# A change to a kernel

A Trainium2 kernel in raw Bass. Each change is traced through the code before it is run; then its result is given, and at the end why.

## The inputs

From the reference program:

~~~python
kernel_name = 'mk_metaformer_d4_conv_nchw256_r4_b13ede'
~~~

The reference program's inputs, by name, type and shape:

~~~text
x: float32 [4, 64, 16, 16]
L0_conv_fc_w: float32 [64, 64]
L0_conv_fc_b: float32 [64]
L0_conv_dist_w: float32 [16, 64]
L0_conv_bn_gamma: float32 [64]
L0_conv_bn_beta: float32 [64]
L0_ffn_router_w: float32 [8, 64]
L0_ffn_w1: float32 [8, 682, 64]
L0_ffn_w2: float32 [8, 64, 682]
L0_ffn_w3: float32 [8, 682, 64]
L1_conv_Wq: float32 [64, 64]
L1_conv_Wk: float32 [16, 64]
L1_conv_Wv: float32 [16, 64]
L1_conv_gamma_q: float32 [64]
L1_conv_beta_q: float32 [64]
L1_conv_gamma_v: float32 [16]
L1_conv_beta_v: float32 [16]
L1_conv_pos_w: float32 [16, 1, 7, 7]
L1_conv_pos_b: float32 [16]
L1_ffn_Wr: float32 [64, 8]
L1_ffn_br: float32 [8]
L1_ffn_W1: float32 [8, 64, 128]
L1_ffn_b1: float32 [8, 128]
L1_ffn_W2: float32 [8, 128, 64]
L1_ffn_b2: float32 [8, 64]
L1_ffn_gamma: float32 [64]
L1_ffn_beta: float32 [64]
L2_conv_w_qkv: float32 [384, 64, 3, 3]
L2_conv_head_scale: float32 [8]
L2_conv_w_out: float32 [64, 128, 1, 1]
L2_conv_gamma: float32 [64]
L2_conv_beta: float32 [64]
L2_ffn_gate_w: float32 [64, 8]
L2_ffn_gate_b: float32 [8]
L2_ffn_w1: float32 [8, 64, 256]
L2_ffn_b1: float32 [8, 256]
L2_ffn_w2: float32 [8, 256, 64]
L2_ffn_b2: float32 [8, 64]
L3_conv_w_l: float32 [32, 64, 3, 3]
L3_conv_s_l: float32 [32]
L3_conv_o_l: float32 [32]
L3_conv_w_r: float32 [32, 64, 3, 3]
L3_conv_s_r: float32 [32]
L3_conv_o_r: float32 [32]
L3_conv_w_t: float32 [32, 64, 3, 3]
L3_conv_s_t: float32 [32]
L3_conv_o_t: float32 [32]
L3_conv_w_b: float32 [32, 64, 3, 3]
L3_conv_s_b: float32 [32]
L3_conv_o_b: float32 [32]
L3_conv_w2: float32 [64, 32, 3, 3]
L3_conv_s2: float32 [64]
L3_conv_o2: float32 [64]
L3_conv_w1: float32 [64, 64, 1, 1]
L3_conv_s1: float32 [64]
L3_conv_o1: float32 [64]
L3_ffn_W_gat: float32 [64, 16]
L3_ffn_att_src: float32 [4, 4]
L3_ffn_att_dst: float32 [4, 4]
L3_ffn_b_gat: float32 [16]
L3_ffn_ln_gamma: float32 [16]
L3_ffn_ln_beta: float32 [16]
L3_ffn_W1: float32 [4, 64, 128]
L3_ffn_b1: float32 [4, 128]
L3_ffn_W2: float32 [4, 128, 64]
L3_ffn_b2: float32 [4, 64]
L3_ffn_edge_index: int32 [2, 262144]
~~~

## The kernel

This version passes the check below. Parts that the changes do not touch are left out, as marked.

~~~python
from contextlib import ExitStack
import numpy as np
import concourse.bass as bass
from concourse import mybir
F32 = mybir.dt.float32
F32R = mybir.dt.float32r
F16 = mybir.dt.float16
I32 = mybir.dt.int32
ALU = mybir.AluOpType
ACT = mybir.ActivationFunctionType
AX = mybir.AxisListType
P = 128
C = 64
B, HH, WW = 4, 16, 16
N = HH * WW
T = B * N
NB = T // P
HALF = 512
# ... lines 19 to 21 left out
        self.sem, self.n, self.base = sem, 0, 0
# ... lines 23 to 31 left out
class Shared:
    def __init__(self, nc, ctx):
        self.nc, self.ctx, self.sems, self.norms, self.backs, self.pads = nc, ctx, {}, 0, 0, 0
        self.dve_step = Chain(self.sem("dve_step"))
        self.act_step = Chain(self.sem("act_step"))
        sb = lambda name, shape: ctx.enter_context(nc.sbuf_tensor(name, shape, F32))
# ... lines 38 to 41 left out
        self.stat = sb("stat", [P, 4, NB])
        self.XT = sb("XT", [C + 1, T])
        self.Y = sb("Y", [C, T])
        self.Y2 = sb("Y2", [P, HALF])
        self.ident = sb("ident", [P, P])
        self.PS = ctx.enter_context(nc.psum_tensor("PS", [P, 8, HALF], F32))
    def sem(self, name):
        if name not in self.sems:
            self.sems[name] = self.nc.alloc_semaphore(name)
        return self.sems[name]
    def retire(self):
        kept = ("dve_step", "act_step", "norm_", "y_", "padded_zero", "early_", "l3k_")
# ... lines 54 to 56 left out
def over(ap, shape):
    return ap.unsqueeze(2).broadcast_to(shape)
def norm_vector(v, m, eps):
    k = m.norms + 1
    do = lambda ins: m.dve_step(v, ins)
    var, dev, rdev = (m.stat[:, j, :] for j in range(1, 4))
# ... lines 63 to 69 left out
    v.tensor_scalar(var.unsqueeze(2), m.moments[:, :, 7:8], eps, None, ALU.add).then_inc(m.sem("norm_var"), 1)
    do(v.tensor_tensor(m.Xn[:], m.X[:], m.moments[:, :, 6:7].broadcast_to(full), ALU.subtract))
    v.wait_ge(m.sem("norm_dev"), k)
# ... lines 73 to 75 left out
def norm_scalar(a, m):
    k = m.norms + 1
    a.wait_ge(m.sem("norm_var"), k)
    a.activation(m.stat[:, 2, :], m.stat[:, 1, :], ACT.Sqrt).then_inc(m.sem("norm_dev"), 1)
    for h in range(2):
        a.wait_ge(m.sem("norm_turned"), 2 * (k - 1) + h + 1)
        a.copy(m.XT[0:C, h * HALF:(h + 1) * HALF], m.PS[0:C, h, :]).then_inc(m.sem("norm_xt"), 1)
def image_copy(eng, m, padded, b, low):
    src = m.PS[0:C, b // 2, (b % 2) * N:(b % 2 + 1) * N].rearrange("c (h w) -> c h w", h=HH)
    dst = padded[low * C:(low + 1) * C, b, 1 - low:1 - low + HH, 1:1 + WW]
    return eng.copy(dst, src) if b < 2 else eng.tensor_copy(dst, src)
def images_scalar(a, m, padded):
    k = m.norms + 1
    a.wait_ge(m.sem("norm_var"), k)
    a.activation(m.stat[:, 2, :], m.stat[:, 1, :], ACT.Sqrt).then_inc(m.sem("norm_dev"), 1)
    a.wait_ge(m.sem("padded_zero"), m.pads + 1)
    a.wait_ge(m.sem("norm_turned"), 2 * (k - 1) + 1)
    for b in range(2):
        for low in range(2):
            image_copy(a, m, padded, b, low).then_inc(m.sem("norm_first"), 1)
    a.copy(m.XT[0:C, 0:HALF], m.PS[0:C, 0, :]).then_inc(m.sem("norm_xt"), 1)
def images_vector(v, m, padded):
    k = m.norms + 1
    v.wait_ge(m.sem("padded_zero"), m.pads + 1)
    v.wait_ge(m.sem("norm_turned"), 2 * (k - 1) + 2)
    for b in range(2, B):
        for low in range(2):
            image_copy(v, m, padded, b, low).then_inc(m.sem("norm_second"), 1)
    v.tensor_copy(m.XT[0:C, HALF:T], m.PS[0:C, 1, :]).then_inc(m.sem("norm_xt"), 1)
def images_tensor(t, m):
    k = m.norms + 1
    t.wait_ge(m.sem("norm_out"), k)
    for j in range(NB):
        last = t.transpose(m.PS[0:C, j // 4, (j % 4) * P:(j % 4 + 1) * P], m.Xn[:, j, :], m.ident[:])
        if j % 4 == 3:
            last.then_inc(m.sem("norm_turned"), 1)
def image_wait(t, m, h):
    t.wait_ge(m.sem("norm_second" if h else "norm_first"), B * (m.pads + 1))
def turn_tensor(t, m):
    t.wait_ge(m.sem("norm_out"), m.norms + 1)
    for j in range(NB):
        last = t.transpose(m.PS[0:C, j // 4, (j % 4) * P:(j % 4 + 1) * P], m.Xn[:, j, :], m.ident[:])
        if j % 4 == 3:
            last.then_inc(m.sem("norm_turned"), 1)
def norm_tensor(t, m):
    turn_tensor(t, m)
    t.wait_ge(m.sem("norm_xt"), 2 * (m.norms + 1))
def high_scalar(a, m, xs):
    k = m.norms + 1
    a.wait_ge(m.sem("norm_var"), k)
    a.activation(m.stat[:, 2, :], m.stat[:, 1, :], ACT.Sqrt).then_inc(m.sem("norm_dev"), 1)
    for h in range(2):
        a.wait_ge(m.sem("norm_turned"), 2 * (k - 1) + h + 1)
        a.copy(xs[0:C, h * HALF:(h + 1) * HALF], m.PS[0:C, h, :]).then_inc(m.sem("norm_xt"), 1)
def low_vector(v, m, xs, h, sem):
    part = slice(h * HALF, (h + 1) * HALF)
    v.wait_ge(m.sem("norm_xt"), 2 * m.norms + h + 1)
    v.tensor_tensor(xs[C:2 * C, part], m.PS[0:C, h, :], xs[0:C, part], ALU.subtract).then_inc(sem, 1)
def back_tensor(t, m, stacked=False):
    t.wait_ge(m.sem("y_ready"), m.backs + 1)
    if stacked:
        for j in range(NB // 2):
            last = t.transpose(m.PS[:, 7, j * P:(j + 1) * P], m.Y2[:, j * P:(j + 1) * P], m.ident[:])
    else:
        for j in range(NB):
            last = t.transpose(m.PS[:, 7, j * C:(j + 1) * C], m.Y[:, j * P:(j + 1) * P], m.ident[0:C, 0:C])
# ... lines 142 to 151 left out
def batch_stats_vector(v, m, rows, src, stats, agg, eps, gamma, beta, scale, shift, tag):
    do = lambda ins: m.dve_step(v, ins)
    for j, s in enumerate(src):
        do(v.bn_stats(stats[0:rows, j, :], s))
    do(v.bn_aggr(agg[0:rows, 0:2], stats[0:rows, 0:len(src), :]))
# ... lines 157 to 161 left out
    v.tensor_tensor(shift, beta, agg[0:rows, 5:6], ALU.subtract).then_inc(m.sem(tag + "_affine"), 1)
    v.wait_ge(m.sem(tag + "_affine"), 1)
def batch_stats_scalar(a, m, rows, agg, tag):
    a.wait_ge(m.sem(tag + "_var"), 1)
    a.activation(agg[0:rows, 3:4], agg[0:rows, 2:3], ACT.Sqrt).then_inc(m.sem(tag + "_dev"), 1)
def softmax_vector(v, m, p, rows, blocks, mx, tag, k):
# ... lines 168 to 170 left out
    v.tensor_tensor(p, p, over(mx, shape), ALU.subtract).then_inc(m.sem(tag + "_less_max"), 1)
# ... lines 172 to 189 left out
def load_stage(nc, m, w):
    with ExitStack() as ctx:
# ... lines 192 to 195 left out
        def _(sp):
            sp.dma_start(m.ident[:], w["ident"]).then_inc(loaded, 16)
            sp.dma_start(xc[:].rearrange("c (b n) -> c b n", b=B), w["x"]).then_inc(loaded, 16)
            sp.dma_start(m.XT[C:C + 1, :], w["ones"]).then_inc(loaded, 16)
            sp.wait_ge(loaded, 48)
        @block.tensor
        def _(t):
            t.wait_ge(loaded, 48)
            for j in range(NB):
                last = t.transpose(m.PS[:, 0, j * C:(j + 1) * C], xc[:, j * P:(j + 1) * P], m.ident[0:C, 0:C])
# ... lines 206 to 210 left out
EMB, NEAR = 16, 24
FAR2 = float(np.nextafter(np.float32(100.0), np.float32(200.0)))
DIST_ROWS = 64 + EMB
def l0_conv_stage(nc, m, w, ew):
    k = m.norms + 1
    with ExitStack() as ctx:
        sb = lambda name, shape: ctx.enter_context(nc.sbuf_tensor("l0c_" + name, shape, F32))
        dist_w, fc_w, bn = sb("dist_w", [C, EMB]), sb("fc_w", [C + 1, C]), sb("bn", [C, 2])
# ... lines 219 to 228 left out
        S = lambda name: m.sem("l0c_" + name)
# ... lines 230 to 232 left out
        def _(sp):
            sp.dma_start(dist_w[:], w["l0_dist_w"]).then_inc(S("w"), 16)
            sp.dma_start(fc_w[:], w["l0_fc_w"]).then_inc(S("w"), 16)
            sp.dma_start(bn[:], w["l0_bn"]).then_inc(S("w"), 16)
# ... lines 237 to 239 left out
        def _(g):
            ew.ready(g)
            for k, buf in enumerate((left, right)):
# ... lines 243 to 251 left out
        def _(a):
            norm_scalar(a, m)
            for h in range(2):
                half = slice(h * HALF, (h + 1) * HALF)
# ... lines 256 to 258 left out
                a.copy(right[0:EMB, half], m.PS[0:EMB, h, :]).then_inc(S("rows"), 1)
                a.mul(left[0:EMB, half], m.PS[0:EMB, h, :], 2.0).then_inc(S("rows"), 1)
                a.activation(left[32:32 + EMB, half], m.PS[0:EMB, h, :], ACT.Square).then_inc(S("rows"), 1)
                a.activation(right[64:64 + EMB, half], m.PS[0:EMB, h, :], ACT.Square).then_inc(S("rows"), 1)
            a.wait_ge(S("lin"), 1)
            a.copy(lin[:, :, 0:C], m.PS[:, 6, :].rearrange("p (n c) -> p n c", n=NB)).then_inc(S("lin_sb"), 1)
            for b in range(B):
                a.wait_ge(S("inc_turned"), b + 1)
                a.copy(incT[:, 2 * b:2 * b + 2, :], m.PS[:, 2 + b, :].rearrange("p (a n) -> p a n", a=2)).then_inc(S("incT"), 1)
            batch_stats_scalar(a, m, C, agg, "l0c_bn")
            a.activation(agg[:, 7:8], m.ident[0:C, 0:1], ACT.Silu).then_inc(S("table"), 1)
            a.wait_ge(S("rdev"), 1)
            a.activation(aff[:, 0:1], bn[:, 0:1], ACT.Copy, scale=agg[:, 4:5]).then_inc(S("scale"), 1)
# ... lines 272 to 274 left out
            a.activation(aff[:, 1:2], agg[:, 5:6], ACT.Identity, bias=bn[:, 1:2], scale=-1.0).then_inc(S("scale"), 1)
# ... lines 276 to 280 left out
        def _(t):
            norm_tensor(t, m)
            t.wait_ge(S("w"), 48)
            for h in range(2):
                t.matmul(m.PS[0:EMB, h, :], dist_w[:], m.XT[0:C, h * HALF:(h + 1) * HALF], start=True, stop=True).then_inc(S("emb"), 1)
# ... lines 286 to 298 left out
            t.transpose(m.PS[:, 7, 0:P], m.ident[:], m.ident[:]).then_inc(S("eye"), 1)
# ... lines 300 to 337 left out
        def _(v):
# ... lines 339 to 343 left out
            def nearest(b):
# ... lines 345 to 347 left out
                for r in range(NEAR // 8):
                    src = near if r == 0 else work
# ... lines 350 to 404 left out
HP = -(-HID // -(-HID // P))
HT = [(j * HP, min(HP, HID - j * HP)) for j in range(-(-HID // HP))]
RAWS = 2
RING0, HIDS, LAG = 3, 6, 4
class L0Weights:
    def __init__(self, nc, ctx, m):
        sb = lambda name, shape, dt=F32: ctx.enter_context(nc.sbuf_tensor("l0w_" + name, shape, dt))
        self.m = m
        self.hi, self.lo = sb("hi", [2 * C, E0, 2, HID], F32R), sb("lo", [2 * C, E0, 2, HID], F32R)
# ... lines 414 to 417 left out
        sb = lambda name, shape: ctx.enter_context(nc.sbuf_tensor("l0w_" + name, shape, F32))
        self.raw = [sb(f"raw{s}", [2 * C, 2, HID]) for s in range(RAWS)]
        self.w2 = sb("w2", [P, E0, len(HT), C])
    def sem(self, name):
        return self.m.sem("early_" + name)
    def load(self, sp, w):
        S, full, tail = self.sem, HT[:-1], HT[-1]
        sp.wait_ge(S("w2_zero"), 1)
        for e in range(E0):
            if e >= RAWS:
                sp.wait_ge(S("split"), e - RAWS + 1)
            for k, name in enumerate(("l0_w1", "l0_w3")):
                for r in range(2):
                    sp.dma_start(self.raw[e % RAWS][r * C:(r + 1) * C, k, :], w[name][e]).then_inc(S(f"raw{e % RAWS}"), 16)
# ... lines 432 to 440 left out
    def split(self, g):
        S = self.sem
        for e in range(E0):
            raw, hi, lo = self.raw[e % RAWS], self.hi[:, e], self.lo[:, e]
            g.wait_ge(S(f"raw{e % RAWS}"), 64 * (e // RAWS + 1))
            g.tensor_tensor(hi, raw[:], self.zeros[:].unsqueeze(2).broadcast_to([2 * C, 2, HID]), ALU.add).then_inc(S("hi"), 1)
            g.wait_ge(S("hi"), 2 * e + 1)
            g.tensor_tensor(lo, raw[:], hi, ALU.subtract).then_inc(S("split"), 1)
            w2, high, low = self.w2[0:HP, e], self.w2p[0:HP, e, :, 0:C], self.w2p[0:HP, e, :, C:2 * C]
            g.wait_ge(S(f"w2_{e}"), 32)
            g.tensor_tensor(high, w2, self.zeros[0:HP, 0:1].unsqueeze(2).broadcast_to([HP, len(HT), C]), ALU.add).then_inc(S("hi"), 1)
            g.wait_ge(S("hi"), 2 * e + 2)
            g.tensor_tensor(low, w2, high, ALU.subtract).then_inc(S("split2"), 1)
def l0_ffn_stage(nc, m, w, ew):
    with ExitStack() as ctx:
        sb = lambda name, shape, dt=F32: ctx.enter_context(nc.sbuf_tensor("l0f_" + name, shape, dt))
# ... lines 457 to 465 left out
        S = lambda name: m.sem("l0f_" + name)
# ... lines 467 to 483 left out
        def _(g):
            def add(e, h):
                g.wait_ge(S("part"), 2 * e + h + 1)
                if e == 0:
                    g.tensor_tensor(acc[:, h, :], part[:, h, :], ew.zeros[:, 0:1].broadcast_to([P, HALF]), ALU.add).then_inc(S("acc"), 1)
# ... lines 489 to 491 left out
            for q, (e, h, j) in enumerate(steps):
                k = HT[j][1]
                if not by_dve[q]:
# ... lines 495 to 497 left out
                    g.tensor_tensor(hid_lo[0:k, q % HIDS, :], hid[0:k, q % HIDS, :], hid_hi[0:k, q % HIDS, :], ALU.subtract).then_inc(S("low_pool"), 1)
# ... lines 499 to 561 left out
        def _(a):
            norm_scalar(a, m)
            a.wait_ge(m.sem("norm_xt"), 2 * m.norms + 2)
# ... lines 565 to 568 left out
            def high(q):
# ... lines 570 to 595 left out
        def _(v):
# ... lines 597 to 627 left out
            v.tensor_tensor(fold[:], m.ident[:, 0:C], m.ident[:, C:2 * C], ALU.add).then_inc(S("fold"), 1)
            norm_vector(v, m, 1e-5)
            v.wait_ge(S("xs"), 1)
            v.tensor_tensor(xs[C:2 * C, :], m.XT[0:C, :], xs[0:C, :], ALU.subtract).then_inc(S("xs"), 1)
# ... lines 632 to 635 left out
            for r, (kind, at) in enumerate(slots[1:], 1):
# ... lines 637 to 642 left out
                elif kind == "gate":
# ... lines 644 to 651 left out
                    if at == E0 - 1:
                        for h, done in enumerate((S("acc"), m.sem("y_ready"))):
                            v.wait_ge(S("acc"), 2 * (E0 - 1) + h)
                            v.tensor_tensor(acc[:, h, :], acc[:, h, :], part[:, h, :], ALU.add).then_inc(done, 1)
                else:
# ... lines 657 to 662 left out
                    if at and by_dve[at - 1]:
# ... lines 664 to 666 left out
                        v.tensor_tensor(hid_lo[0:kb, b % HIDS, :], hid[0:kb, b % HIDS, :], hid_hi[0:kb, b % HIDS, :], ALU.subtract).then_inc(S("low_dve"), 1)
# ... lines 668 to 674 left out
def l1_conv_stage(nc, m, w):
    with ExitStack() as ctx:
        sb = lambda name, shape, dt=F32: ctx.enter_context(nc.sbuf_tensor("l1c_" + name, shape, dt))
        raw7, raw = sb("raw7", [2 * C, VD]), sb("raw", [2 * C, 7, P])
        hi7, lo7, hi, lo = sb("hi7", [2 * C, VD], F32R), sb("lo7", [2 * C, VD], F32R), sb("hi", [2 * C, 7, P], F32R), sb("lo", [2 * C, 7, P], F32R)
# ... lines 680 to 693 left out
        S = lambda name: m.sem("l1c_" + name)
        rows_of = lambda j: VD if j == 0 else P
        bank = lambda j: 2 + 2 * (j % 3)
# ... lines 697 to 699 left out
        def _(sp):
            for k in range(2):
                half = slice(k * C, (k + 1) * C)
                sp.dma_start(raw7[half], w["l1_wv7"]).then_inc(S("raw7"), 16)
                sp.dma_start(raw[half, 0:2, :], w["l1_wv"]).then_inc(S("raw"), 16)
                sp.dma_start(raw[half, 2:6, :], w["l1_wq"]).then_inc(S("raw"), 16)
                sp.dma_start(raw[half, 6, :], w["l1_wk"]).then_inc(S("raw"), 16)
            for dst, src in ((bn6[:, 0:2, :], "l1_bnv"), (bn6[:, 2:6, :], "l1_bnq"), (bn7[:, 0, :], "l1_bnv7")):
                sp.dma_start(dst, w[src]).then_inc(S("bn"), 16)
            for dst, src in ((pos_w, "l1_pos_w"), (pos_b, "l1_pos_b"), (pick, "l1_pick")):
                sp.dma_start(dst[:], w[src]).then_inc(S("w"), 16)
            sp.wait_ge(S("vimg"), B)
            for r in range(R1):
                sp.dma_start(vrow[r * VD:(r + 1) * VD], vimg[:, :, r:r + HH, :]).then_inc(S("vrow"), 16)
        @block.gpsimd
        def _(g):
# ... lines 716 to 720 left out
            for k, (whole, high, low) in enumerate(((raw7[:], hi7[:], lo7[:]), (raw[:, 0:2, :], hi[:, 0:2, :], lo[:, 0:2, :]))):
                if k == 1:
                    g.wait_ge(S("raw"), 96)
                nothing = zeros[:, 0:1] if k == 0 else zeros[:, 0:1].unsqueeze(2)
                g.tensor_tensor(high, whole, nothing.broadcast_to(whole.shape), ALU.add).then_inc(S("hi"), 1)
                g.wait_ge(S("hi"), k + 1)
                g.tensor_tensor(low, whole, high, ALU.subtract).then_inc(S("split"), 1)
            g.wait_ge(S("high"), 1)
            g.tensor_tensor(lo[:, 2:7, :], raw[:, 2:7, :], hi[:, 2:7, :], ALU.subtract).then_inc(S("split"), 1)
        @block.tensor
        def _(t):
# ... lines 732 to 759 left out
            for j in range(7):
                t.wait_ge(S("split"), 1 if j == 0 else 2 if j < 3 else 3)
                if j == 3:
                    project(0, P, (hi[:, 6, :], lo[:, 6, :])).then_inc(S("key"), 1)
# ... lines 764 to 766 left out
                project(bank(j), rows_of(j), (hi7[:], lo7[:]) if j == 0 else (hi[:, j - 1, :], lo[:, j - 1, :])).then_inc(S("proj"), 1)
# ... lines 768 to 777 left out
        def _(a):
            high_scalar(a, m, xs)
            a.wait_ge(S("raw"), 96)
            a.copy(hi[:, 2:7, :], raw[:, 2:7, :]).then_inc(S("high"), 1)
            def take(j):
                a.wait_ge(S("proj"), j + 1)
                a.copy(proj[:, j - 1, :].rearrange("p (k f) -> p k f", k=2), m.PS[:, bank(j):bank(j) + 2, :]).then_inc(S("taken"), 1)
            def deviations(part, tag):
                a.wait_ge(S(tag + "_var"), 1)
                a.activation(part[:, :, 3:4], part[:, :, 2:3], ACT.Sqrt).then_inc(S(tag + "_dev"), 1)
# ... lines 788 to 823 left out
        def _(v):
# ... lines 825 to 828 left out
            v.wait_ge(S("bn"), 48)
            def statistics(j, agg):
# ... lines 831 to 835 left out
                for h in range(2):
                    src = proj[:, j - 1, h * HALF:(h + 1) * HALF] if j else m.PS[0:rows, bank(0) + h, :]
# ... lines 838 to 840 left out
            def affine(agg, aff, bn, tag):
# ... lines 842 to 847 left out
                v.tensor_tensor(aff[:, :, 1:2], bn[:, :, 1:2], agg[:, :, 5:6], ALU.subtract).then_inc(S(tag + "_affine"), 1)
# ... lines 849 to 884 left out
def l1_ffn_stage(nc, m, w, codes):
    with ExitStack() as ctx:
        sb = lambda name, shape, dt=F32: ctx.enter_context(nc.sbuf_tensor("l1f_" + name, shape, dt))
        wr, br = sb("wr", [C, E1]), sb("br", [B, E1])
        raw, b1 = sb("raw", [2 * C, E1, F1]), sb("b1", [F1, E1])
        hi, lo = sb("hi", [2 * C, E1, F1], F32R), sb("lo", [2 * C, E1, F1], F32R)
# ... lines 891 to 905 left out
        S = lambda name: m.sem("l1f_" + name)
        codes.packing(nc, ctx)
        nw = 8
        bank = lambda j: (2, 3, 1, 7)[j % 4]
# ... lines 910 to 912 left out
        def _(sp):
            for k in range(2):
                sp.dma_start(raw[k * C:(k + 1) * C, :, :], w["l1_w1"]).then_inc(S("raw"), 16)
            for dst, src in ((wr, "l1_wr"), (br, "l1_br"), (b1, "l1_b1"), (w2, "l1_w2"), (b2, "l1_b2"),
                             (lnw, "l1_ln"), (pickb, "pick4"), (ones, "ones4")):
                sp.dma_start(dst[:], w[src]).then_inc(S("w"), 16)
            codes.load(sp, w)
        @block.gpsimd
        def _(g):
# ... lines 922 to 924 left out
            g.wait_ge(S("raw"), 32)
            for k in range(2):
                part = slice(k * E1 // 2, (k + 1) * E1 // 2)
                shape = [2 * C, E1 // 2, F1]
                g.tensor_tensor(hi[:, part, :], raw[:, part, :], zeros[:, 0:1].unsqueeze(2).broadcast_to(shape), ALU.add).then_inc(S("hi"), 1)
                g.wait_ge(S("hi"), k + 1)
                g.tensor_tensor(lo[:, part, :], raw[:, part, :], hi[:, part, :], ALU.subtract).then_inc(S("split"), 1)
        @block.tensor
        def _(t):
            def up(j):
# ... lines 935 to 938 left out
                for part in (hi, lo):
                    last = t.matmul(m.PS[:, bank(j), :], part[:, e, :], xs[:, h * HALF:(h + 1) * HALF], start=(part is hi), stop=(part is lo))
# ... lines 941 to 953 left out
            t.transpose(m.PS[0:E1, 4, 0:B], rt[:, 0, 0:E1], m.ident[0:B, 0:B])
# ... lines 955 to 964 left out
            for j, (h, e) in enumerate(steps):
# ... lines 966 to 972 left out
        def _(a):
            def gelu(j):
                h, e = steps[j]
                a.wait_ge(S("up"), j + 1)
                a.activation(hid[:, j, :], m.PS[:, bank(j), :], ACT.Gelu, bias=b1[:, e:e + 1]).then_inc(S("hid"), 1)
            norm_scalar(a, m)
            a.wait_ge(m.sem("norm_xt"), 2 * m.norms + 2)
            a.copy(xs[0:C, :], m.XT[0:C, :]).then_inc(S("xs"), 1)
# ... lines 981 to 985 left out
            a.copy(gateT[:], m.PS[0:E1, 4, 0:B]).then_inc(S("gateT"), 1)
            a.wait_ge(S("b2g"), 1)
            m.act_step(a, a.copy(b2g[:], m.PS[:, 6, 0:B // 2]))
# ... lines 989 to 995 left out
            a.activation(m.stat[:, 2, :], m.stat[:, 1, :], ACT.Sqrt).then_inc(S("dev"), 1)
        @block.vector
        def _(v):
# ... lines 999 to 1001 left out
            v.wait_ge(m.sem("norm_xt"), 2 * m.norms + 2)
            do(v.tensor_reduce(mean[:], m.XT[0:C, :].rearrange("c (b n) -> c b n", b=B), AX.X, ALU.add))
            v.tensor_scalar(mean[:], mean[:], 1.0 / N, None, ALU.mult).then_inc(S("mean"), 1)
            v.wait_ge(S("xs"), 1)
            v.tensor_tensor(xs[C:2 * C, :], m.XT[0:C, :], xs[0:C, :], ALU.subtract).then_inc(S("xs"), 1)
# ... lines 1007 to 1021 left out
            v.tensor_tensor(rt[:, 0, 0:E1], rt[:, 0, 0:E1], mx[:].broadcast_to([B, E1]), ALU.subtract).then_inc(S("less_top"), 1)
# ... lines 1023 to 1034 left out
            mean8, var8, dev8, rdev8 = (m.stat[:, j, :] for j in range(4))
            full = [P, NB, C]
            turned, view = turned_result(m, True)
            do(v.tensor_tensor(view(R), view(m.Xn), turned, ALU.add))
            do(v.tensor_reduce(mean8, R[:], AX.X, ALU.add))
            do(v.tensor_scalar(mean8, mean8, 1.0 / C, None, ALU.mult))
            do(v.tensor_tensor(R[:], R[:], over(mean8, full), ALU.subtract))
# ... lines 1042 to 1047 left out
            do(v.tensor_tensor(R[:], R[:], lnw[:, 0:1, :].broadcast_to(full), ALU.mult))
            do(v.tensor_tensor(R[:], R[:], lnw[:, 1:2, :].broadcast_to(full), ALU.add))
            do(v.tensor_tensor(m.X[:], m.X[:], R[:], ALU.add))
    m.norms += 1
    m.backs += 1
HEADS2, D2 = 8, 16
INNER2 = HEADS2 * D2
PADH, PADW = HH + 2, WW + 2
TAPS = [(dy, dx) for dy in range(3) for dx in range(3)]
PAIRS = [(dy, dx) for dy in (0, 2) for dx in range(3)]
QUAD = 32
# ... lines 1059 to 1065 stand in the diff
        far = sb("far", [P, HEADS2, 2 * N])
# ... lines 1067 to 1074 stand in the diff
        root, root_hi, root_b = sb("root", [P, 2, T]), sb("root_hi", [P, 2, T], F32R), sb("root_b", [P, 2, T])
# ... lines 1076 to 1081 stand in the diff
        S = lambda name: m.sem("l2c_" + name)
        nw = 6 + 16
        quads = [(p, b) for p in range(2) for b in range(B)]
        n = 2 * len(quads)
        head_of = lambda r, p: 2 * r + p
# ... lines 1087 to 1097 stand in the diff
            for p in range(2):
                for r in range(4):
                    g = head_of(r, p)
                    rows = slice(QUAD * r, QUAD * (r + 1))
                    sp.dma_start(same[:, p, rows], w["head"][:, g, 0:QUAD]).then_inc(S("w"), 16)
# ... lines 1103 to 1123 stand in the diff
                t.wait_ge(S("squares"), x + 1)
                if c >= 2:
                    t.wait_ge(S("root"), c - 1)
                if c == 1:
                    t.wait_ge(S("rz"), 1)
                for h in range(2):
# ... lines 1130 to 1139 stand in the diff
                r, p = g // 2, g % 2
                for j in range(2):
                    last = t.matmul(m.PS[QUAD * r:QUAD * (r + 1), 5, p * N:(p + 1) * N], ones[:], pb[:, g, j * N:(j + 1) * N],
                                    start=(j == 0), stop=(j == 1), tile_position=(0, QUAD * r))
# ... lines 1144 to 1156 stand in the diff
            def sums(u):
                p, b = quads[u // 2]
                t.wait_ge(S("norms"), 3 + p)
                if u:
                    t.wait_ge(S("log"), u)
                else:
                    t.wait_ge(S("root"), 4)
                for z in range(2):
                    for r in (2 * (u % 2), 2 * (u % 2) + 1):
                        rows = slice(QUAD * r, QUAD * r + 4)
                        at = b * N + z * P
                        last = t.matmul(m.PS[:, 4 + r % 2, z * N:(z + 1) * N], norms[0][rows, p, at:at + P], norms[1][rows, p, b * N:(b + 1) * N],
                                        start=True, stop=True, tile_position=(QUAD * r, 0))
                last.then_inc(S("den"), 1)
            def scores(k):
# ... lines 1172 to 1177 left out
                for z in range(2):
                    for r in range(4):
                        rows = slice(QUAD * r, QUAD * (r + 1))
# ... lines 1181 to 1198 left out
            for j in range(NB):
                last = t.transpose(m.PS[:, 6 + j // 4, (j % 4) * P:(j % 4 + 1) * P], vc[:, j * P:(j + 1) * P], m.ident[:])
# ... lines 1201 to 1207 left out
                if k:
                    values(k - 1)
                if 2 * k + 4 < n:
                    sums(2 * k + 4)
            values(len(quads) - 1)
            t.wait_ge(S("log"), n)
            for h in range(2):
                t.wait_ge(S("o"), len(quads) - 2 + 2 * h)
                for p in range(2):
                    last = t.matmul(m.PS[0:C, 4 + h, :], wo[:, p, :], o[:, p, h * HALF:(h + 1) * HALF], start=(p == 0), stop=(p == 1))
                last.then_inc(S("out"), 1)
# ... lines 1219 to 1225 stand in the diff
            for g in range(HEADS2):
                a.activation(pb[:, g], far[:, g], ACT.Exp).then_inc(S("pb"), 1)
            flat = lambda x: x.rearrange("p (k f) -> p k f", k=2)
            a.wait_ge(S("conv"), 2)
            a.activation(flat(k2[:]), m.PS[:, 2:4, :], ACT.Square).then_inc(S("squares"), 1)
            for p in range(2):
                a.activation(flat(kz[:, p, :]), m.PS[:, 2:4, :], ACT.Copy, scale=parity[:, p:p + 1]).then_inc(S("k_done"), 1)
            a.wait_ge(S("ones"), 2)
            def root_of(c):
                x, p = roots[c]
                a.wait_ge(S("sums"), c + 1)
                if c >= 2:
                    a.wait_ge(S("norms"), c - 1)
                a.activation(flat(root[:, c % 2, :]), m.PS[:, root_bank(c):root_bank(c) + 2, :], ACT.Sqrt, bias=smooth[:, 0:1]).then_inc(S("root"), 1)
                a.wait_ge(S("root"), c + 1)
                a.copy(root_hi[:, c % 2, :], root[:, c % 2, :]).then_inc(S("root_hi"), 1)
# ... lines 1242 to 1244 left out
            a.activation(flat(q2[:]), m.PS[:, 0:2, :], ACT.Square).then_inc(S("squares"), 1)
# ... lines 1246 to 1248 left out
            def log(u):
                a.wait_ge(S("den"), u + 1)
                if u >= R:
                    a.wait_ge(S("wgt"), u - R + 1)
                a.activation(den[:, u % R], m.PS[:, 4:6, :], ACT.Ln, bias=smooth[:, 0:1]).then_inc(S("log"), 1)
            def weight(u):
# ... lines 1255 to 1257 left out
                a.activation(wgt[:, u % W], den[:, u % R], ACT.Exp).then_inc(S("wgt"), 1)
# ... lines 1259 to 1262 left out
                if u + 3 < n:
                    log(u + 3)
            batch_stats_scalar(a, m, C, agg, "l2c_bn")
            a.wait_ge(m.sem("l2c_bn_affine"), 1)
            for h in range(2):
                ins = a.activation(m.Y[:, h * HALF:(h + 1) * HALF], m.PS[0:C, 4 + h, :], ACT.Relu, bias=aff[0:C, 1:2], scale=aff[0:C, 0:1])
                ins.then_inc(m.sem("y_ready"), 1) if h else m.act_step(a, ins)
        @block.vector
        def _(v):
            do = lambda ins: m.dve_step(v, ins)
            v.memset(ones[:], 1.0).then_inc(S("ones"), 1)
# ... lines 1274 to 1280 stand in the diff
            do(v.tensor_scalar(hs[:], hs[:], 0.4 - 0.003, 0.003, ALU.mult, ALU.add))
            do(v.tensor_tensor(hs[:], hs[:], hs[:], ALU.mult))
            do(v.tensor_scalar(hs[:], hs[:], -2.0, None, ALU.mult))
            do(v.reciprocal(hs[:], hs[:]))
            for g in range(HEADS2):
                v.tensor_scalar(far[:, g], dis[:], hs[:, g:g + 1], None, ALU.mult).then_inc(S("far"), 1)
            for x in range(2):
                high = (row[:, 0:2], row[:, 0:3:2])[x]
                low = (row[:, 2:4], row[:, 1:4:2])[x]
                do(v.tensor_tensor(sign[:, x, 1:2], low[:, 0:1], low[:, 1:2], ALU.add))
                do(v.tensor_tensor(sign[:, x, 0:1], high[:, 0:1], high[:, 1:2], ALU.add))
                do(v.tensor_tensor(sign[:, x, 0:1], sign[:, x, 0:1], sign[:, x, 1:2], ALU.subtract))
# ... lines 1293 to 1296 left out
            def split_rows(c):
                x, p = roots[c]
                v.wait_ge(S("root"), c + 1)
                if c >= 2:
                    v.wait_ge(S("norms"), c - 1)
                do(v.tensor_scalar(root_b[:, c % 2, :], root[:, c % 2, :], sign[:, x, 1:2], None, ALU.mult))
                v.wait_ge(S("root_hi"), c + 1)
                v.scalar_tensor_tensor(out=norms[x][:, p, :], in0=root_hi[:, c % 2, :], scalar=sign[:, x, 0:1], in1=root_b[:, c % 2, :],
                                       op0=ALU.mult, op1=ALU.add).then_inc(S("norms"), 1)
# ... lines 1306 to 1339 left out
            batch_stats_vector(v, m, C, [m.PS[0:C, 4, :], m.PS[0:C, 5, :]], stats, agg, 1e-5,
                               bn[0:C, 0:1], bn[0:C, 1:2], aff[0:C, 0:1], aff[0:C, 1:2], "l2c_bn")
            back_vector(v, m)
    m.norms += 1
    m.backs += 1
    m.pads += 1
# ... lines 1346 to 1348 left out
def l2_ffn_stage(nc, m, w, codes):
    with ExitStack() as ctx:
        sb = lambda name, shape, dt=F32: ctx.enter_context(nc.sbuf_tensor("l2f_" + name, shape, dt))
        gw = sb("gw", [C + 1, E2])
        raw, w2, b1, b2 = sb("raw", [2 * C, E2, F2]), sb("w2", [P, E2, 2, C]), sb("b1", [P, E2, 2]), sb("b2", [E2, C])
        hi, lo = sb("hi", [2 * C, E2, F2], F32R), sb("lo", [2 * C, E2, F2], F32R)
# ... lines 1355 to 1365 left out
        S = lambda name: m.sem("l2f_" + name)
# ... lines 1367 to 1369 left out
        rows = lambda h: slice(h * C, (h + 1) * C)
        half = lambda h: slice(h * HALF, (h + 1) * HALF)
# ... lines 1372 to 1377 left out
        def _(sp):
            for dst, src in ((gw, "l2_gw"), (b1, "l2_b1")):
                sp.dma_start(dst[:], w[src]).then_inc(S("w_first"), 16)
            for r in range(2):
                sp.dma_start(raw[r * C:(r + 1) * C, :, :], w["l2_w1"]).then_inc(S("raw"), 16)
            for dst, src in ((w2, "l2_w2"), (b2, "l2_b2")):
                sp.dma_start(dst[:], w[src]).then_inc(S("w"), 16)
            sp.dma_start(pick32[:], w["sel16"][0:E2]).then_inc(S("pick32"), 16)
        @block.gpsimd
        def _(g):
# ... lines 1388 to 1391 left out
            for j, x in enumerate((0.0, 10000.0, -10000.0)):
                g.memset(fill[:, j:j + 1], x).then_inc(S("const"), 1)
            g.wait_ge(S("zeros"), 1)
            g.wait_ge(S("raw"), 32)
            for e in range(E2):
                g.tensor_tensor(hi[:, e, :], raw[:, e, :], zeros[:, 0:1].broadcast_to([2 * C, F2]), ALU.add).then_inc(S("hi"), 1)
                g.wait_ge(S("hi"), e + 1)
                g.tensor_tensor(lo[:, e, :], raw[:, e, :], hi[:, e, :], ALU.subtract).then_inc(S("split"), 1)
# ... lines 1400 to 1403 left out
        def _(t):
            norm_tensor(t, m)
            t.wait_ge(S("w_first"), 32)
            for j in range(NB):
                last = t.matmul(m.PS[:, 0, j * E2:(j + 1) * E2], m.XT[:, j * P:(j + 1) * P], gw[:], start=True, stop=True)
            last.then_inc(S("logits"), 1)
            def ups(p):
                for q in (2 * p, 2 * p + 1):
# ... lines 1412 to 1416 left out
                    for part in (hi, lo):
# ... lines 1418 to 1437 left out
            for p in range(pairs):
# ... lines 1439 to 1441 left out
                if p == 4:
# ... lines 1443 to 1445 left out
                    last.then_inc(S("turned"), 1)
# ... lines 1447 to 1466 left out
        def _(a):
            norm_scalar(a, m)
            a.wait_ge(m.sem("norm_xt"), 2 * m.norms + 2)
            a.copy(xs[0:C, :], m.XT[0:C, :]).then_inc(S("xs"), 1)
            softmax_scalar(a, m, prob[:, :, 0:E2], "l2f", 1)
            a.wait_ge(S("w_first"), 32)
            for q, (e, j, h) in enumerate(steps):
# ... lines 1474 to 1477 left out
                if q == 8:
                    a.wait_ge(S("turned"), 1)
                    a.copy(probT[:].rearrange("e (k f) -> e k f", k=2), m.PS[0:E2, 0:2, :]).then_inc(S("probT"), 1)
                for e in mask_after.get(q, ()):
                    a.wait_ge(S("mask"), e + 1)
                    a.copy(wide[:, e, :], m.PS[:, e % 2, :]).then_inc(S("wide"), 1)
        @block.vector
        def _(v):
# ... lines 1486 to 1488 left out
            v.wait_ge(m.sem("norm_xt"), 2 * m.norms + 2)
            v.wait_ge(S("xs"), 1)
            v.tensor_tensor(xs[C:2 * C, :], m.XT[0:C, :], xs[0:C, :], ALU.subtract).then_inc(S("xs"), 1)
# ... lines 1492 to 1534 left out
AGO = 2
# ... lines 1536 to 1549 left out
class Codes:
    def __init__(self, nc, ctx, m):
        sb = lambda name, shape, dt=F32: ctx.enter_context(nc.sbuf_tensor("l3k_" + name, shape, dt))
# ... lines 1553 to 1565 left out
        sb = lambda name, shape, dt: ctx.enter_context(nc.sbuf_tensor("l3k_" + name, shape, dt))
# ... lines 1567 to 1570 left out
    def sem(self, name):
        return self.m.sem("l3k_" + name)
# ... lines 1573 to 1576 left out
        S, do, go, edge, code, key = self.sem, lambda ins: self.m.dve_step(v, ins), self.m.dve_step.go_on, self.edge, self.code, self.key
# ... lines 1578 to 1618 left out
    def hist_tensor(self, t, part):
        t.wait_ge(self.sem("hot"), 2 * FINE)
        high, low = (self.hot[:, x].rearrange("p d n -> p (d n)") for x in range(2))
# ... lines 1622 to 1626 left out
        S, do, go, m = self.sem, lambda ins: self.m.dve_step(v, ins), self.m.dve_step.go_on, self.m
# ... lines 1628 to 1635 left out
        S, do, go, m = self.sem, lambda ins: self.m.dve_step(v, ins), self.m.dve_step.go_on, self.m
# ... lines 1637 to 1654 left out
    def most_tensor(self, t):
        S, m = self.sem, self.m
# ... lines 1657 to 1662 left out
        t.transpose(m.PS[0:1, 7, P:2 * P], self.most[:, 1:2], m.ident[:]).then_inc(S("most_turned"), 1)
    def rounds_vector(self, v):
        S, do, m, top, rounds = self.sem, lambda ins: self.m.dve_step(v, ins), self.m, self.top, self.rounds
# ... lines 1666 to 1673 left out
def l3_conv(nc, m, w, codes):
    with ExitStack() as ctx:
        sb = lambda name, shape: ctx.enter_context(nc.sbuf_tensor("l3c_" + name, shape, F32))
        w4, w2, w1 = sb("w4", [P, len(PAIRS), P]), sb("w2", [P, 9, C]), sb("w1", [C, C])
        so4, so = sb("so4", [P, 2]), sb("so", [P, 4])
        xp, pp = sb("xp", [P, B, PADH, PADW]), sb("pp", [P, B, PADH, PADW])
# ... lines 1680 to 1682 left out
        S = lambda name: m.sem("l3c_" + name)
# ... lines 1684 to 1697 left out
        def _(sp):
            for dst, src in ((w4, "l3_w4"), (w2, "l3_w2"), (w1, "l3_w1"), (so4, "l3_so4"), (keep, "keep")):
                sp.dma_start(dst[:], w[src]).then_inc(S("w"), 16)
# ... lines 1701 to 1703 left out
        def _(g):
            g.memset(xp[:], 0.0).then_inc(m.sem("padded_zero"), 1)
            g.wait_ge(m.sem("padded_zero"), m.pads + 1)
# ... lines 1707 to 1718 left out
            t.wait_ge(m.sem("norm_xt"), 2 * (m.norms + 1))
# ... lines 1720 to 1755 left out
        def _(v):
# ... lines 1757 to 1762 left out
            for h in range(2):
                half = slice(h * HALF, (h + 1) * HALF)
# ... lines 1765 to 1798 left out
def l3_edges(nc, m, w, codes, countT, r):
    with ExitStack() as ctx:
        sb = lambda name, shape, dt=F32: ctx.enter_context(nc.sbuf_tensor("l3e_" + name, shape, dt))
# ... lines 1802 to 1815 left out
        S = lambda name: m.sem("l3e_" + name)
# ... lines 1817 to 1830 left out
        def _(g):
# ... lines 1832 to 1839 left out
            for s in range(SEGS - 1):
                for h in range(2):
                    half = slice(h * HALF, (h + 1) * HALF)
# ... lines 1843 to 1845 left out
        def _(v):
# ... lines 1847 to 1933 left out
            for h in range(2):
                half = slice(h * HALF, (h + 1) * HALF)
# ... lines 1936 to 1952 left out
        def _(t):
# ... lines 1954 to 1963 left out
            def segment(s):
                bank = lambda h: m.PS[:, 2 * (s % AGO) + h, :]
# ... lines 1966 to 2052 left out
        sb = lambda name, shape, dt=F32: ctx.enter_context(nc.sbuf_tensor("l3r_" + name, shape, dt))
# ... lines 2054 to 2056 left out
        self.adT, self.hi, self.pair = sb("adT", [16, T], F32R), sb("hi", [P, NB, 8], F32R), sb("pair", [P, NB, 16])
        self.hf, self.ad = sb("hf", [P, NB, HEADS3, QUAD]), sb("ad", [P, NB, 8])
        self.low, self.neg = sb("low", [P, NB, HEADS3]), sb("neg", [P, NB, HEADS3])
# ... lines 2060 to 2070 left out
def l3_attend(nc, m, w, ctx, countT, r, out):
    sb = lambda name, shape: ctx.enter_context(nc.sbuf_tensor("l3f_" + name, shape, F32))
# ... lines 2073 to 2075 left out
    hf, ad, low, neg, top, plain, adT, pair, pick16, vecs = r.hf, r.ad, r.low, r.neg, r.top, r.plain, r.adT, r.pair, r.pick16, r.vecs
# ... lines 2077 to 2087 left out
    S = lambda name: m.sem("l3f_" + name)
# ... lines 2089 to 2097 left out
        for dst, src in ((w2[:], w["l3_fw2"]), (b2[:], w["l3_fb2"].unsqueeze(0))):
# ... lines 2099 to 2231 left out
        def turn(i, u, last=False):
# ... lines 2233 to 2314 left out
    for j, (dy, dx) in enumerate(PAIRS):
        for low in range(2):
# ... lines 2317 to 2319 left out
def layout(i):
# ... lines 2321 to 2367 left out
    wo = np.zeros((2, 4, QUAD, C), f)
# ... lines 2369 to 2377 left out
    dy, dx = (yy[:, None] - yy[None]) / f(HH), (xx[:, None] - xx[None]) / f(WW)
# ... lines 2379 to 2411 left out
~~~

## The check

Each version is built for the chip and then run in the instruction-level simulator with its race detector on. The run must end, and the outputs must be finite and agree with the reference within bounds. A version can fail by a data race, a semaphore race, a deadlock, NaN or inf, wrong values, a read of memory that it has not written, or a refusal by the build. The simulator fills memory that was never written with NaN and refuses most reads of bytes that still belong to an earlier tile.

## Change 1, to the kernel above

~~~diff
--- before.py
+++ after.py
@@ -1059,7 +1059,8 @@
 def l2_conv_stage(nc, m, w, codes):
     with ExitStack() as ctx:
         sb = lambda name, shape, dt=F32: ctx.enter_context(nc.sbuf_tensor("l2c_" + name, shape, dt))
-        wqkv, wo, bn = sb("wqkv", [P, len(PAIRS), 3, P]), sb("wo", [P, 2, C]), sb("bn", [P, 2])
+        hi = sb("hi", [P, 3, 9, P], F32R)
+        wo, bn = sb("wo", [P, 2, C]), sb("bn", [P, 2])
         hs, parity = sb("hs", [P, HEADS2]), sb("parity", [P, 2])
         same = sb("same", [P, 2, P])
         dis = sb("dis", [P, 2 * N])
@@ -1067,8 +1068,10 @@
         pb = sb("pb", [P, HEADS2, 2 * N])
         ones, smooth = sb("ones", [P, QUAD]), sb("smooth", [P, 1])
         rz = sb("rz", [P, 2, N])
-        xp = sb("xp", [P, B, PADH, PADW])
-        q, q2, k2 = sb("q", [P, T]), sb("q2", [P, T]), sb("k2", [P, T])
+        xp = sb("xp", [P, B, PADH, PADW], F32R)
+        blank = sb("blank", [P, 2])
+        q, k2, lo_v = sb("q", [P, T]), sb("k2", [P, T]), sb("lo", [C, 9, P], F32R)
+        q2 = k2
         kz = sb("kz", [P, 2, T])
         vc, vt = sb("vc", [P, T]), sb("vt", [P, NB, HEADS2, QUAD])
         row, sign = sb("row", [P, 4]), sb("sign", [P, 2, 2])
@@ -1076,6 +1079,9 @@
         norms = [sb("kn", [P, 2, T], F32R), sb("qn", [P, 2, T], F32R)]
         R, W = 4, 2
         den, wgt, att = sb("den", [P, R, 2, 2 * N]), sb("wgt", [P, W, 2, 2 * N]), sb("att", [P, R, 2, 2 * N])
+        raw = den[:].rearrange("p r z n -> p (r z n)")[:, 0:27 * P].rearrange("p (z t o) -> p z t o", z=3, t=9)
+        room = lambda x: x[0:C].rearrange("p x n -> p (x n)")[:, 0:9 * P].rearrange("p (t o) -> p t o", t=9)
+        lo = (room(norms[1]), room(root_hi), lo_v[:])
         codes.kept = att[:].rearrange("p r z n -> p (r z n)")[:, 0:PER]
         o = root_b
         stats, agg, aff = sb("stats", [P, 2, 6]), sb("agg", [P, 8]), sb("aff", [P, 2])
@@ -1087,11 +1093,15 @@
         heads = lambda x, u: x[:, head_of(2 * (u % 2), quads[u // 2][0]):head_of(2 * (u % 2) + 1, quads[u // 2][0]) + 1:2, :]
         roots = [(x, p) for x in range(2) for p in range(2)]
         root_bank = lambda c: (6, 4)[c % 2]
+        turned = lambda b: m.PS[0:C, b // 2, (b % 2) * N:(b % 2 + 1) * N].rearrange("c (h w) -> c h w", h=HH)
         block = ctx.enter_context(nc.Block())
         @block.sync
         def _(sp):
             for z in (1, 0, 2):
-                sp.dma_start(wqkv[:, :, z, :], w["l2_wqkv"][:, :, z, :]).then_inc(S(f"w_conv{z}"), 16)
+                for half in range(2):
+                    for dy in range(3):
+                        src = w["l2_wqkv"][(dy % 2) * C:(dy % 2 + 1) * C, 3 * (dy // 2):3 * (dy // 2) + 3, z, :]
+                        sp.dma_start(raw[half * C:(half + 1) * C, z, 3 * dy:3 * dy + 3, :], src).then_inc(S(f"w_conv{z}"), 16)
             for dst, src in ((hs, "l2_hs"), (dis, "dis"), (parity, "parity")):
                 sp.dma_start(dst[:], w[src]).then_inc(S("w_first"), 16)
             sp.dma_start(bn[:], w["l2_bn"]).then_inc(S("w"), 16)
@@ -1103,21 +1113,29 @@
                     sp.dma_start(wo[rows, p, :], w["l2_wo"][QUAD * (g % 4):QUAD * (g % 4 + 1), g // 4, :]).then_inc(S("w"), 16)
         @block.gpsimd
         def _(g_):
-            g_.memset(xp[:], 0.0).then_inc(m.sem("padded_zero"), 1)
+            g_.memset(blank[:], 0.0).then_inc(S("blank"), 1)
+            g_.wait_ge(S("blank"), 1)
+            g_.tensor_copy(xp[:].rearrange("p b h w -> p (b h w)"), blank[:, 0:1].broadcast_to([P, B * PADH * PADW])).then_inc(m.sem("padded_zero"), 1)
             g_.wait_ge(m.sem("padded_zero"), m.pads + 1)
             g_.memset(vt[:], 0.0).then_inc(S("vt_zero"), 1)
             g_.wait_ge(S("vt_zero"), 1)
+            for j, z in enumerate((1, 0, 2)):
+                g_.wait_ge(S("high"), j + 1)
+                g_.tensor_tensor(lo[z], raw[0:C, z], hi[0:C, z], ALU.subtract).then_inc(S("low"), 1)
             g_.wait_ge(S("far"), HEADS2)
             for u in range(n):
                 g_.wait_ge(S("log"), u + 1)
                 g_.tensor_tensor(den[:, u % R], heads(far, u), den[:, u % R], ALU.subtract).then_inc(S("exponent"), 1)
         @block.tensor
         def _(t):
-            images_tensor(t, m)
+            turn_tensor(t, m)
             def conv(z, h, bank):
-                for j, (dy, dx) in enumerate(PAIRS):
-                    last = t.matmul(m.PS[:, bank, :], wqkv[:, j, z, :], xp[:, 2 * h:2 * h + 2, dy:dy + HH, dx:dx + WW],
-                                    start=(j == 0), stop=(j == len(PAIRS) - 1))
+                images = slice(2 * h, 2 * h + 2)
+                for j, (dy, dx) in enumerate(TAPS):
+                    t.matmul(m.PS[:, bank, :], hi[:, z, j, :], xp[:, images, dy:dy + HH, dx:dx + WW], start=(j == 0), stop=False)
+                t.wait_ge(S("low"), 1 + (1, 0, 2).index(z))
+                for j, (dy, dx) in enumerate(TAPS):
+                    last = t.matmul(m.PS[:, bank, :], lo[z][:, j, :], xp[0:C, images, dy:dy + HH, dx:dx + WW], start=False, stop=(j == len(TAPS) - 1))
                 last.then_inc(S("conv"), 1)
             def norm_rows(c):
                 x, p = roots[c]
@@ -1130,10 +1148,10 @@
                     last = t.matmul(m.PS[:, root_bank(c) + h, :], same[:, p, :], (k2, q2)[x][:, h * HALF:(h + 1) * HALF], start=True, stop=True)
                 last.then_inc(S("sums"), 1)
             for h in range(2):
-                image_wait(t, m, h)
-                t.wait_ge(S("w_conv1"), 16)
+                t.wait_ge(S("image_high"), 2 * h + 2)
+                t.wait_ge(S("image_low"), 2 * h + 2)
+                t.wait_ge(S("high"), 1)
                 conv(1, h, 2 + h)
-            t.wait_ge(m.sem("norm_xt"), 2 * (m.norms + 1))
             t.wait_ge(S("pb"), HEADS2)
             t.wait_ge(S("ones"), 1)
             for g in range(HEADS2):
@@ -1144,13 +1162,13 @@
             last.then_inc(S("z"), 1)
             t.wait_ge(S("w"), 16 * (1 + 16))
             norm_rows(0)
-            t.wait_ge(S("w_conv0"), 16)
+            t.wait_ge(S("high"), 2)
             conv(0, 0, 0)
             norm_rows(1)
             conv(0, 1, 1)
             norm_rows(2)
             t.wait_ge(S("k_done"), 2)
-            t.wait_ge(S("w_conv2"), 16)
+            t.wait_ge(S("high"), 3)
             conv(2, 0, 2)
             norm_rows(3)
             conv(2, 1, 3)
@@ -1219,7 +1237,23 @@
             back_tensor(t, m)
         @block.scalar
         def _(a):
-            images_scalar(a, m, xp)
+            k = m.norms + 1
+            a.wait_ge(m.sem("norm_var"), k)
+            a.activation(m.stat[:, 2, :], m.stat[:, 1, :], ACT.Sqrt).then_inc(m.sem("norm_dev"), 1)
+            def round_high(z):
+                a.wait_ge(S(f"w_conv{z}"), 96)
+                a.copy(hi[:, z], raw[:, z]).then_inc(S("high"), 1)
+            round_high(1)
+            a.wait_ge(m.sem("padded_zero"), m.pads + 1)
+            for b in range(B):
+                if b % 2 == 0:
+                    a.wait_ge(m.sem("norm_turned"), 2 * (k - 1) + b // 2 + 1)
+                a.copy(xp[0:C, b, 1:1 + HH, 1:1 + WW], turned(b)).then_inc(S("image_high"), 1)
+                if b % 2:
+                    a.wait_ge(S("image_high"), b + 1)
+                    a.copy(m.XT[0:1, 0:1], m.ident[0:1, 0:1]).then_inc(m.sem("norm_xt"), 1)
+            round_high(0)
+            round_high(2)
             a.wait_ge(S("w_first"), 48)
             a.activation(hs[:], hs[:], ACT.Exp, scale=-1.0).then_inc(S("minus_exp"), 1)
             a.wait_ge(S("far"), HEADS2)
@@ -1274,7 +1308,10 @@
             v.memset(smooth[:], 1e-4).then_inc(S("ones"), 1)
             do(v.tensor_reduce(row[:], m.ident[:].rearrange("p (r j) -> p j r", r=4)[:, 0:4, :], AX.X, ALU.add))
             norm_vector(v, m, 1e-6)
-            images_vector(v, m, xp)
+            v.wait_ge(m.sem("padded_zero"), m.pads + 1)
+            for b in range(B):
+                v.wait_ge(S("image_high"), 2 * (b // 2) + 2)
+                v.tensor_tensor(xp[C:2 * C, b, 1:1 + HH, 1:1 + WW], turned(b), xp[0:C, b, 1:1 + HH, 1:1 + WW], ALU.subtract).then_inc(S("image_low"), 1)
             v.wait_ge(S("minus_exp"), 1)
             do(v.tensor_scalar(hs[:], hs[:], 1.0, None, ALU.add))
             do(v.reciprocal(hs[:], hs[:]))
~~~

### Trace

1. Hunks in order.
 - Allocation: `wqkv` leaves. `hi` [128,3,9,128] F32R, `lo_v` and `blank` arrive, `xp` becomes F32R, `q2 = k2`.
 - Views: `raw` lies over `den`; `lo` lies over `norms[1]`, `root_hi` and `lo_v`.
 - Sync: 6 DMAs per z into `raw`, semaphores `w_conv{z}`.
 - GpSimd: `xp` zeroed by a copy, three subtracts, semaphore `low`.
 - Tensor: `turn_tensor`, `conv` as 9 + 9 matmuls; waits on `image_high`, `image_low`, `high`, `low`; the `norm_xt` wait leaves.
 - Scalar: `images_scalar` replaced inline; `norm_xt` raised by a one-element copy to `m.XT[0:1, 0:1]`.
 - Vector: `images_vector` replaced by four subtracts.

2. Weight DMAs. For dy=0 the source is rows 0:64, pairs 0:3; for dy=1 rows 64:128, pairs 0:3; for dy=2 rows 0:64, pairs 3:6. The old upper half of `xp` started at row `1 - low` = 0, so its pair dy=0 carried tap dy=1. The three slices are therefore taps 0-8 in `TAPS` order. Two halves times three DMAs is 6, and 6*16 = 96, the value `round_high` waits for. `raw` takes 27*128 = 3456 of 4*2*512 = 4096 elements of `den`.

3. Is `raw` overwritten too early? `den` is first written by `log(0)`, which waits `S("den")` 1 from `sums(0)`, which waits `S("root")` 4. Root 4 needs `norm_rows(3)`, issued after `conv(2, 0, 2)`, which waited `low` 3. The GpSimd read of `raw[0:C, 2]` is finished by then, and the ACT reads stand behind `high` 3. Closed.

4. Is `lo` overwritten too early?
 - `lo[1]` is in `root_hi`, first written in `root_of(0)` after `sums` 1. `norm_rows(0)` follows both `conv(1, ...)` calls on TensorE, and the Trainium skill's TensorE page says matmuls complete in program order.
 - `lo[0]` is in `norms[1]`, written from c=2 after `root` 3, hence after `norm_rows(2)`, which follows `conv(0, 1, 1)`.
 - Each view needs 1152 of 2048 elements. Both orders hold.

5. `q2 = k2`: the second Square overwrites what `norm_rows(0)` and `norm_rows(1)` read. It reads banks 0:2, complete only at `conv` 4. `conv(0, 1, 1)` is issued after `norm_rows(1)`, so that fourth increment implies the reads are done. The wait in front of the Square is among lines left out; its need for both banks predates the change.

6. Image path, banks 0 and 1. ACT copies b=0,1 from bank 0, then b=2,3 from bank 1 after the second `norm_turned`. The DVE waits `image_high` 2 for b=0,1 and 4 for b=2,3, so it reads bank 0 while ACT may read bank 1, never the same bank with ACT. Tensor waits 2 and 4 on both image semaphores before `conv(1, h, 2 + h)`, so `conv(0, 0, 0)` writes bank 0 only after `image_low` 4. The removed `norm_xt` wait is thereby replaced.

7. Operands and first writers. GpSimd touches SBUF only. `blank` is set and waited for before the copy. `xp` borders come from that copy, and ACT and GpSimd-ordered writes wait `padded_zero`. The DVE subtract has one PSUM input and one SBUF input. All matmul operands of `conv` are F32R: `hi`, `lo`, `xp`. The terms are high weight times (high + low image) over 128 partitions, and low weight times high image over 64. Space grows by 13824 + 4608 + 8 - 9216 - 4096 = 5128 bytes a partition; the total cannot be formed.

8. Does the stage itself run to its end? ACT: `round_high(1)` waits a DMA, then `padded_zero` from GpSimd's second instruction. GpSimd waits `high` 1, 2, 3, which ACT gives in the order 1, 0, 2. DVE waits `image_high`, then `minus_exp`, which ACT gives after `round_high(2)`. No cycle. The two `m.XT[0:1, 0:1]` writes raise `norm_xt` by 2 as before; the second stands behind `image_high` 4, from ACT copies later than the first.

9. Removed blocks and the semaphores that go with them. `images_scalar` raised `norm_first` 2*2 = 4 times, `images_vector` raised `norm_second` 4 times. Neither is raised in this stage any more. Does anything else count on them? `retire` keeps the prefix "norm_", so their values pass from stage to stage, and `image_wait` waits for `B * (m.pads + 1)`, an absolute total over padded stages.

10. The end of `l2_conv_stage` still has `m.pads += 1`. `l3_conv` follows with `m.pads` = 1: its `g.wait_ge(m.sem("padded_zero"), m.pads + 1)` wants 2, which holds since `xp`'s copy raised it. It declares `xp` with `PADH, PADW` and pair weights `w4 [P, len(PAIRS), P]`, the layout `image_copy` makes with its two `low` halves. Its tensor lines 1708 to 1718 are left out, yet the helpers take `padded` as a parameter and scale by `m.pads`, which only a second caller needs.

11. With `image_wait` in `l3_conv`: target 4*(1+1) = 8 on `norm_first`. Increments before the change: 4 in layer 2, 4 in layer 3, total 8. After: 0 + 4 = 4. TensorE waits at 4 for 8, and no later instruction raises it; `norm_second` stands the same. The other engines then wait for the convolution's results.

12. Weighing. The layer-2 stage closes on races, aliases and values; its space growth is an open minor risk, the XT writes a smaller one. The lost increments are met on every schedule if `l3_conv` uses the image helpers, which its layout indicates although the calls are not printed. The forecast is a hang in layer 3's convolution, with `norm_first` at 4 against 8.

Verdict before the run: it deadlocks (chance of passing: 14 in 100).

### Result

The version deadlocked.

~~~text
DeadlockException: Deadlock detected!
simulate(): machine quiescent with 48 timeline(s) still parked — deadlock:
  core 0 I-5616: parked on SemWait { wait: SyncWait { sync_type: semaphore, id: 119, ant_name: Some("norm_first"), wait_mode: sem_ge_imm, wait_value: Some(8), wait_reg: None }, receive_overhead_ns: 29 }
  core 0 I-5699: parked on SemWait { wait: SyncWait { sync_type: semaphore, id: 126, ant_name: Some("l3c_branch"), wait_mode: sem_ge_imm, wait_value: Some(1), wait_reg: None }, receive_overhead_ns: 8 }
[cut]
~~~

## Trying a fix

Steps 9 and 11 found it: `norm_first`, id 119, is parked at 8, the total of two padded stages; `l3c_branch` follows, and the list is cut. The repair can restore four raises each of `norm_first` and `norm_second` in layer 2; renaming its image semaphores also serves unprinted absolute waits.

~~~diff
--- before.py
+++ after.py
@@ -1149,6 +1149,6 @@
                 last.then_inc(S("sums"), 1)
             for h in range(2):
-                t.wait_ge(S("image_high"), 2 * h + 2)
-                t.wait_ge(S("image_low"), 2 * h + 2)
+                t.wait_ge(m.sem("norm_first"), B * m.pads + 2 * h + 2)
+                t.wait_ge(m.sem("norm_second"), B * m.pads + 2 * h + 2)
                 t.wait_ge(S("high"), 1)
                 conv(1, h, 2 + h)
@@ -1249,7 +1249,7 @@
                 if b % 2 == 0:
                     a.wait_ge(m.sem("norm_turned"), 2 * (k - 1) + b // 2 + 1)
-                a.copy(xp[0:C, b, 1:1 + HH, 1:1 + WW], turned(b)).then_inc(S("image_high"), 1)
+                a.copy(xp[0:C, b, 1:1 + HH, 1:1 + WW], turned(b)).then_inc(m.sem("norm_first"), 1)
                 if b % 2:
-                    a.wait_ge(S("image_high"), b + 1)
+                    a.wait_ge(m.sem("norm_first"), B * m.pads + b + 1)
                     a.copy(m.XT[0:1, 0:1], m.ident[0:1, 0:1]).then_inc(m.sem("norm_xt"), 1)
             round_high(0)
@@ -1311,6 +1311,6 @@
             v.wait_ge(m.sem("padded_zero"), m.pads + 1)
             for b in range(B):
-                v.wait_ge(S("image_high"), 2 * (b // 2) + 2)
-                v.tensor_tensor(xp[C:2 * C, b, 1:1 + HH, 1:1 + WW], turned(b), xp[0:C, b, 1:1 + HH, 1:1 + WW], ALU.subtract).then_inc(S("image_low"), 1)
+                v.wait_ge(m.sem("norm_first"), B * m.pads + 2 * (b // 2) + 2)
+                v.tensor_tensor(xp[C:2 * C, b, 1:1 + HH, 1:1 + WW], turned(b), xp[0:C, b, 1:1 + HH, 1:1 + WW], ALU.subtract).then_inc(m.sem("norm_second"), 1)
             v.wait_ge(S("minus_exp"), 1)
             do(v.tensor_scalar(hs[:], hs[:], 1.0, None, ALU.add))
~~~

Four high copies bring `norm_first` to 4 and four low subtracts bring `norm_second` to 4 before layer 3 adds four to each, so both targets of 8 are met. Layer 2 keeps its order, since `m.pads` is 0 there, and no memory is added. What remains is a fault behind the deadlock, such as wrong values from the new split or a left-out line counting on the old helpers. That risk is modest, so a pass is likely. Chance of passing: 88 in 100.

The patched version passed the check.

The run confirms that four raises of each image semaphore in layer 2 suffice for the check; the patched version was not run on a chip. The patch cures the fault and keeps the split, with two semaphores fewer. That layer 3 adds four to each is an inference from left-out lines. `image_wait` with a target for layer 3 alone is another place to mend. No hunk was tested alone.

## Why change 1 failed

A `wait_ge` target must be reachable from the increments that remain. `retire` lists "norm_" among its kept prefixes, so a count raised in one stage is part of the total in the next. Before the change, `images_scalar` and `images_vector` in layer 2 supplied that part. A chip would be harmed too (not run): the Trainium skill's page on debugging hangs names unsatisfiable semaphore waits as a cause.

The trace in hindsight. Steps 9 and 11 decided it, and recounted they hold, as do 96 per weight slice, 3456 of 4096 elements and 5128 bytes of growth. Steps 10 and 11 inferred the `image_wait` call in `l3_conv` from layout, and the message bears it out. Step 5 rested on an unprinted wait before the second Square. The patched version keeps layer 2's memory layout, its aliases and the `m.XT` writes, so its pass settles these and the open space doubt of step 12 for the simulator.

To carry over. When a change removes a block that raises a semaphore kept across stages, list every later wait whose target is a running total over stages, and recount it against the increments that are left.
